# A change to a kernel

A Trainium2 kernel in Tile for eight cores. Each change is traced through the code before it is run; then its result is given, and at the end why.

## The inputs

From the reference program:

~~~python
kernel_name = 'mk_seq_preln_d1_jaxref_r8_70b0e6'
~~~

The reference program's inputs, by name, type and shape, before any split over the cores:

~~~text
L0_attn_x: bfloat16 [1, 1024, 256]
L0_attn_Wq: bfloat16 [256, 256]
L0_attn_bq: bfloat16 [256]
L0_attn_Wk: bfloat16 [256, 256]
L0_attn_bk: bfloat16 [256]
L0_attn_Wv: bfloat16 [256, 256]
L0_attn_bv: bfloat16 [256]
L0_attn_Wo: bfloat16 [256, 256]
L0_attn_bo: bfloat16 [256]
L0_ffn_gate_w: bfloat16 [256, 768]
L0_ffn_up_w: bfloat16 [256, 768]
L0_ffn_down_w: bfloat16 [768, 256]
L0_ffn_gate_scale: bfloat16 [768]
L0_ffn_up_scale: bfloat16 [768]
L0_ffn_down_scale: bfloat16 [256]
~~~

## The kernel

This version passes the check below.

~~~python
import numpy as np
import ml_dtypes
from contextlib import ExitStack
import concourse.bass as bass
from concourse import mybir
BF = mybir.dt.bfloat16
F32 = mybir.dt.float32
I16 = mybir.dt.int16
ALU = mybir.AluOpType
ACTF = mybir.ActivationFunctionType
G8 = [list(range(8))]
ALL8 = ("core_a", "core_b", "hbm")
NH, E, FI = 16, 256, 768
def input_shard_spec():
    return {"L0_attn_x": (None, ALL8, None)}
def _const_tables():
    hm = np.zeros((128, 8, 128), np.float32)
    for p in range(128):
        hm[p, p // 16] = 1.0
    d = np.arange(128) % 16
    theta = np.power(10000.0, -(d // 2 * 2).astype(np.float64) / 16.0).astype(np.float32)
    sign = np.where(d % 2 == 0, -1.0, 1.0)
    slot = np.arange(128)
    per = []
    for r in range(8):
        mask = (slot[:, None] <= 8 * np.arange(16)[None, :] + r).astype(np.float64)
        ang = ((128 * r + slot)[None, :].astype(np.float32) * theta[:, None]).astype(np.float64)
        per.append(np.concatenate([np.cos(ang), np.sin(ang) * sign[:, None], mask], axis=1))
    b = lambda a: a.astype(ml_dtypes.bfloat16)
    cen = (np.eye(256) - 1.0 / 256).reshape(2, 128, 256).transpose(1, 0, 2).reshape(128, 512)
    return b(np.concatenate([hm.reshape(128, 1024), cen], axis=1)), b(np.concatenate(per, axis=0))
def kernel(tc, ins, outs):
    nc = tc.nc
    out = outs[0]
    hm_np, tab_np = _const_tables()
    hm_d = nc.inline_tensor(hm_np, name="head_tab")
    tab_d = nc.inline_tensor(tab_np, name="core_tab")
    V, S, P, G, SP = nc.vector, nc.scalar, nc.tensor, nc.gpsimd, nc.sync
    with ExitStack() as st:
        sb = st.enter_context(tc.sbuf_pool(name="sb", bufs=1))
        ps = st.enter_context(tc.psum_pool(name="ps", bufs=1))
        T = lambda shape, dt, name: sb.tile(shape, dt, name=name)
        B = lambda bank, shape, dt, name, off=0: ps.tile(shape, dt, name=name, offset=2048 * bank + off)
        st.enter_context(tc.manual_schedule())
        x_sb = T([128, E], BF, "x_sb"); xq_sb = T([128, E], BF, "xq_sb")
        tab = T([128, 272], BF, "tab"); ident = T([128, 128], BF, "ident"); hmc = T([128, 1536], BF, "hmc")
        hmx = hmc[:, 0:1024].rearrange("p (h q) -> p h q", h=8)
        cen = hmc[:, 1024:1536].rearrange("p (t e) -> p t e", t=2)
        wk = T([128, 2, E], BF, "wk"); wq = T([128, 2, E], BF, "wq")
        wv = T([128, 2, E], BF, "wv"); wo = T([128, 2, E], BF, "wo")
        brow = T([128, 3, E], BF, "brow"); brs = T([128, 2, E], BF, "brs"); borow = T([1, E], BF, "borow"); dsrow = T([1, E], BF, "dsrow"); gsrow = T([1, 2, 128], BF, "gsrow")
        fw = T([128, 768], BF, "fw")
        wt = lambda n: ins[n][:, :].rearrange("(t p) e -> p t e", p=128)
        row = lambda n: ins[n][:].rearrange("(o f) -> o f", o=1)
        V.memset(brow[:], 0.0)
        SP.dma_start(out=x_sb[:], in_=ins["L0_attn_x"][0])
        S.dma_start(out=wq[:], in_=wt("L0_attn_Wq"))
        S.dma_start(out=wk[:], in_=wt("L0_attn_Wk"))
        for i, b in enumerate(("bq", "bk", "bv")):
            G.dma_start(out=brow[0:1, i, :], in_=row("L0_attn_" + b))
        pid = SP.partition_id()
        S.dma_start(out=wv[:], in_=wt("L0_attn_Wv"))
        SP.dma_start(out=tab[:], in_=tab_d[bass.ds(pid * 128, 128), :])
        SP.dma_start(out=hmc[:], in_=hm_d[:, :])
        ti = SP.snap(pid * 3 // 4)
        SP.dma_start(out=fw[:, 0:256].rearrange("p (k c) -> p k c", k=2), in_=wt("L0_ffn_gate_w").rearrange("p k (t c) -> t p k c", t=6)[bass.ds(ti, 1)].rearrange("o p k c -> (o p) k c"))
        SP.dma_start(out=fw[:, 256:512].rearrange("p (k c) -> p k c", k=2), in_=wt("L0_ffn_up_w").rearrange("p k (t c) -> t p k c", t=6)[bass.ds(ti, 1)].rearrange("o p k c -> (o p) k c"))
        SP.dma_start(out=fw[:, 512:768], in_=ins["L0_ffn_down_w"][bass.ds(ti * 128, 128), :])
        SP.dma_start(out=wo[:], in_=wt("L0_attn_Wo"))
        SP.dma_start(out=gsrow[:, 0, :], in_=row("L0_ffn_gate_scale")[:, bass.ds(ti * 128, 128)])
        SP.dma_start(out=gsrow[:, 1, :], in_=row("L0_ffn_up_scale")[:, bass.ds(ti * 128, 128)])
        SP.dma_start(out=dsrow[:], in_=row("L0_ffn_down_scale"))
        SP.dma_start(out=borow[:], in_=row("L0_attn_bo"))
        mask = tab[:, 256:272]
        dz = T([128, 512], BF, "dz"); V.memset(dz[:], 0.0)
        mhalf = T([128, 1], F32, "mhalf"); V.memset(mhalf[:], -0.5)
        dum = T([128, 1], F32, "dum")
        S.activation(dum[:], mhalf[:], ACTF.Exp)
        onef = T([128, 128], BF, "onef"); V.memset(onef[:], 1.0)
        ones = onef[0:1, :]
        G.affine_select(out=ident[:], in_=onef[:], compare_op=ALU.is_equal, fill=0.0, base=0, pattern=[[-1, 128]], channel_multiplier=1)
        vp = T([128, NH, 17], BF, "vp")
        V.memset(vp[:, :, 16:17], 1.0)
        Pt = [T([128, 8, 128], BF, "P%d" % R) for R in range(8)]
        V.memset(Pt[4][:, :, 0:64], 0.0)
        V.memset(brs[:], 0.0)
        for R in (1, 2):
            V.memset(Pt[R][:, :, 0:16 * R], 0.0)
        dmy = B(7, [128, 512], F32, "dmy")
        def spin(n, w=512, d=None):
            for _ in range(n):
                P.matmul((d or dmy)[:, 0:w], lhsT=dz[:, 0:128], rhs=dz[:, 0:w], start=True, stop=True)
        def ln_stats(src, nm):
            stt = T([128, 6], F32, nm + "s"); mv = T([128, 2], F32, nm + "mv")
            ve = T([128, 1], F32, nm + "ve"); rs = T([128, 1], F32, nm + "rs")
            V.bn_stats(stt[:], src)
            V.bn_aggr(mv[:], stt[:])
            V.tensor_scalar(ve[:], mv[:, 1:2], 1e-5, None, ALU.add)
            G.tensor_tensor(rs[:], ve[:], mhalf[:], ALU.pow)
            return mv, rs
        def ln_apply(dst, src, st_):
            V.tensor_scalar(dst, src, st_[0][:, 0:1], st_[1][:], ALU.subtract, ALU.mult)
        swp = lambda ap: ap.rearrange("p (i s) -> p i s", s=2)[:, :, ::-1]
        def w_transpose(p, w, t):
            for k in range(2):
                P.transpose(p[:, k, :], w[:, t, k * 128:(k + 1) * 128], ident[:])
        def bias_mm(p, bi, half):
            for s in range(2):
                P.matmul(p[:, s, :], lhsT=(brs if s else brow)[:, bi, half * 128:half * 128 + 128], rhs=onef[:], start=(s == 0), stop=False, skip_group_check=True)
        def proj(p, wT, half):
            for s in range(2):
                for k in range(2):
                    P.matmul(p[:, s, :], lhsT=wT[half][s][:, k, :], rhs=xnT[:, k, :], start=False, stop=(k == 1), skip_group_check=True)
        kg = [T([128, 8, 128], BF, "kg%d" % i) for i in range(2)]
        qg = [T([128, 128], BF, "qg%d" % i) for i in range(2)]
        vg = T([128, 8, NH * 17], BF, "vg")
        wgl = T([128, 8, 768], BF, "wgl")
        ccm = tc.collective(replica_groups=G8, shared_outs=[xq_sb[:], kg[0][:], qg[0][:], qg[1][:], kg[1][:], vg[:], wgl[:]], sems=7)
        cc = ccm.__enter__()
        sems = cc.sems
        waits = []
        def bcast(dst, src, **kw):
            i = len(waits)
            waits.append((sems[i], cc.remote_dma_broadcast_einops(dst, src, remote_sem=sems[i], **kw), dst))
        def acquire(*ids):
            for i in ids:
                cc.wait_inc(waits[i][0], waits[i][1], acquire=[waits[i][2]])
        wTs = {n: [[T([128, 2, 128], BF, "%sT%d%d" % (n, t, s)) for s in range(2)] for t in range(2)] for n in ("wq", "wk")}
        def evac_half(n, t, p):
            S.copy(wTs[n][t][0][:], p[:])
            S.copy(wTs[n][t][1][:].rearrange("p k (i s) -> p k i s", s=2), p[:].rearrange("p k (i s) -> p k i s", s=2)[:, :, :, ::-1])
        spin(5)
        stk = ln_stats(x_sb[:], "lnk")
        xn = T([128, E], BF, "xn"); xnT = T([128, 2, 128], BF, "xnT")
        ln_apply(xn[:], x_sb[:], stk)
        V.tensor_copy(brs[0:1].rearrange("p k (i s) -> p (k i) s", s=2), swp(brow[0:1, 0:2, :].rearrange("p k f -> p (k f)")))
        pwT = [B(i, [128, 2, 128], BF, "pw%d" % i) for i in range(4)]
        wl = (("wq", 0, wq), ("wk", 0, wk), ("wq", 1, wq), ("wk", 1, wk))
        def w_prep(i):
            n, t, w = wl[i]
            w_transpose(pwT[i], w, t)
            evac_half(n, t, pwT[i])
        w_prep(0)
        spin(1, 256)
        w_prep(1)
        w_prep(2)
        pq = [B(4, [128, 2, 128], F32, "pq0"), B(0, [128, 2, 128], F32, "pq1")]
        pk = [B(5, [128, 2, 128], F32, "pk0"), B(1, [128, 2, 128], F32, "pk1")]
        xp = B(6, [128, 2, 128], BF, "xp")
        for k in range(2):
            P.transpose(xp[:, k, :], xn[:, k * 128:(k + 1) * 128], ident[:])
        V.tensor_copy(xnT[:], xp[:])
        bcast(xq_sb[:], x_sb[:], rearrange="R (c S) f -> S (R c) f", sizes={"c": 16, "S": 8})
        for R in (3, 5):
            V.memset(Pt[R][:, :, 0:16 * R], 0.0)
        for R in (7, 6):
            G.memset(Pt[R][:, :, 0:16 * R], 0.0)
        w_prep(3)
        bias_mm(pq[0], 0, 0)
        bias_mm(pk[0], 1, 0)
        kT = [T([128, 128], BF, "kT%d" % i) for i in range(2)]
        qs = [T([128, 8, 16], BF, "qs%d" % i) for i in range(2)]
        t_ = {}
        def rmul(p, nm):
            t_[nm] = T([128, 2, 128], BF, "r" + nm)
            V.tensor_tensor(t_[nm][:], p[:], tab[:, 0:256].rearrange("p (s q) -> p s q", s=2), ALU.mult)
        def radd(dst, nm):
            r = (lambda ap: ap.rearrange("p (c s) -> p c s", s=8)) if nm[0] == "q" else (lambda ap: ap)
            V.tensor_tensor(dst, r(t_[nm][:, 0, :]), r(t_[nm][:, 1, :]), ALU.add)
        A2A = dict(rearrange="R p (S c) -> S p (R c)", sizes={"S": 8, "c": 16})
        qbd = [[T([128, 4, 128], BF, "qbd%d%d" % (i, g)) for g in range(2)] for i in range(2)]
        def expand(half):
            for hg in range(2):
                V.tensor_tensor(qbd[half][hg][:], qg[half][:].unsqueeze(1).broadcast_to([128, 4, 128]), hmx[:, 4 * hg:4 * hg + 4, :], ALU.mult)
        proj(pq[0], wTs["wq"], 0)
        rmul(pq[0], "q0")
        proj(pk[0], wTs["wk"], 0)
        rmul(pk[0], "k0")
        radd(qs[0][:].rearrange("p s c -> p c s"), "q0")
        radd(kT[0][:], "k0")
        bcast(qg[0][:], qs[0][:].rearrange("p s c -> p (s c)"), **A2A)
        bcast(kg[0][:], kT[0][:], repeat="R p f -> S p R f")
        wvT = T([128, 2, E], BF, "wvT"); woT = T([128, 2, E], BF, "woT"); woc = T([128, 2, E], BF, "woc")
        pwv = B(6, [128, 2, 2, 128], BF, "pwv")
        for t in range(2):
            w_transpose(pwv[:, t], wv, t)
        S.copy(wvT[:].rearrange("p k (t f) -> p t k f", t=2), pwv[:])
        bias_mm(pq[1], 0, 1)
        bias_mm(pk[1], 1, 1)
        proj(pq[1], wTs["wq"], 1)
        rmul(pq[1], "q1")
        proj(pk[1], wTs["wk"], 1)
        rmul(pk[1], "k1")
        pv = B(3, [128, E], F32, "pv")
        P.matmul(pv[:], lhsT=onef[:], rhs=brow[:, 2, :], start=True, stop=False)
        for k in range(2):
            P.matmul(pv[:], lhsT=xnT[:, k, :], rhs=wvT[:, k, :], start=False, stop=(k == 1))
        S.copy(vp[:, :, 0:16], pv[:].rearrange("p (h d) -> p h d", d=16))
        bcast(vg[:], vp[:].rearrange("p h d -> p (h d)"), repeat="R p f -> S p R f")
        acquire(1, 2)
        expand(0)
        radd(qs[1][:].rearrange("p s c -> p c s"), "q1")
        radd(kT[1][:], "k1")
        bcast(qg[1][:], qs[1][:].rearrange("p s c -> p (s c)"), **A2A)
        bcast(kg[1][:], kT[1][:], repeat="R p f -> S p R f")
        pwo = B(0, [128, 2, 2, 128], BF, "pwo"); pwc = B(1, [128, 2, E], F32, "pwc")
        for t in range(2):
            w_transpose(pwo[:, t], wo, t)
        for k in range(2):
            for t in range(2):
                P.matmul(pwc[:, k, :], lhsT=wo[:, t, k * 128:(k + 1) * 128], rhs=cen[:, t, :], start=(t == 0), stop=(t == 1))
        S.copy(woT[:].rearrange("p k (t f) -> p t k f", t=2), pwo[:])
        S.copy(woc[:], pwc[:])
        pgs = B(5, [128, 385], F32, "pgs")
        scl = T([128, 384], BF, "scl"); usb = T([128, 1], F32, "usb")
        P.matmul(pgs[:, 0:128], lhsT=ones, rhs=gsrow[:, 0, :], start=True, stop=True)
        P.matmul(pgs[:, 128:384], lhsT=ones, rhs=dsrow[:], start=True, stop=True)
        P.matmul(pgs[:, 384:385], lhsT=gsrow[:, 1, :], rhs=ones[:, 0:1], start=True, stop=True)
        V.tensor_copy(scl[:], pgs[:, 0:384])
        V.tensor_copy(usb[:], pgs[:, 384:385])
        acquire(0)
        px = B(7, [128, E], F32, "px")
        sx = T([128, 6], F32, "sx"); mx = T([128, 2], F32, "mx"); xbc = T([128, E], BF, "xbc")
        def x_bo(p):
            P.matmul(p, lhsT=ones, rhs=borow[:], start=True, stop=False)
            P.matmul(p, lhsT=ident[:], rhs=xq_sb[:], start=False, stop=True)
        x_bo(px[:])
        po = [B(6, [128, 8, 17], F32, "po0"), None]
        def po_zero(half):
            P.matmul(po[half][:].rearrange("p h d -> p (h d)"), lhsT=dz[:, 0:128], rhs=dz[:, 0:136], start=True, stop=True)
        fe = T([128, 768], BF, "fe"); fq = T([128, 768], BF, "fq")
        f2 = lambda t: t[:, 0:256].rearrange("p (k c) -> p k c", k=2)
        round_ops = [
            lambda: V.tensor_scalar(fe[:].bitcast(I16), fw[:].bitcast(I16), 0x7F80, None, ALU.bitwise_and),
            lambda: V.tensor_scalar(fe[:], fe[:], 2.0 ** -6, 24.0, ALU.max, ALU.mult),
            lambda: V.tensor_tensor(fw[:], fw[:], fe[:], ALU.add),
            lambda: V.tensor_tensor(fw[:], fw[:], fe[:], ALU.subtract),
            lambda: V.tensor_tensor(f2(fq), f2(fw), scl[:, 0:128].unsqueeze(1).broadcast_to([128, 2, 128]), ALU.mult),
            lambda: V.tensor_copy(fq[:, 256:512], fw[:, 256:512]),
            lambda: V.scalar_tensor_tensor(fq[:, 512:768], fw[:, 512:768], usb[:], scl[:, 128:384], ALU.mult, ALU.mult),
        ]
        chunks = [(0, c) for c in ((4,), (0,), (1, 7), (2, 6), (3, 5))] + [(1, c) for c in ((0,), (1, 7), (2, 6), (3, 5), (4,))]
        SLB = (4, 2, 0)
        sviews = {}
        def smm(c):
            half, Rs = chunks[c]
            one = Rs == (4,)
            Sp = B(SLB[c % 3], [128, 2, 256 if one else 512], F32, "S%d" % c)
            off = 0
            views = []
            for R in Rs:
                w = 128 - 16 * R
                for hg in range(2):
                    P.matmul(Sp[:, hg, off:off + 4 * w].rearrange("p (h q) -> p h q", h=4), lhsT=kg[half][:, R, :],
                             rhs=qbd[half][hg][:, :, 16 * R:], start=True, stop=True)
                views.append((R, Sp[:, :, off:off + 4 * w].rearrange("p g (h q) -> p g h q", h=4)))
                off += 4 * w
            sviews[c] = views
        def exps(c):
            for R, v in sviews[c]:
                S.activation(Pt[R][:, :, 16 * R:].rearrange("p (g h) q -> p g h q", g=2), v, ACTF.Exp, scale=0.25)
        def masks(c):
            for R, v in sviews[c]:
                dg = Pt[R][:, :, 16 * R:16 * R + 16]
                V.tensor_tensor(dg, dg, mask.unsqueeze(1).broadcast_to([128, 8, 16]), ALU.mult)
        def scores(c):
            smm(c); exps(c); masks(c)
        def pvs(c):
            half, Rs = chunks[c]
            for R in Rs:
                for h in range(8):
                    P.matmul(po[half][:, h, :], lhsT=Pt[R][:, h, :], rhs=vg[:, R, (half * 8 + h) * 17:(half * 8 + h + 1) * 17],
                             start=False, stop=True, skip_group_check=True)
        oT = T([128, 2, 128], BF, "oT")
        def normalise(half):
            rd = T([128, 8], F32, "rd%d" % half); on = T([128, 8, 16], BF, "on%d" % half)
            V.reciprocal(rd[:], po[half][:, :, 16])
            V.tensor_tensor(on[:], po[half][:, :, 0:16], rd[:].unsqueeze(2).broadcast_to([128, 8, 16]), ALU.mult)
            return on
        def o_transpose(half, on):
            P.transpose(op[half], on[:].rearrange("p h d -> p (h d)"), ident[:])
            V.tensor_copy(oT[:, half, :], op[half])
        scores(0)
        V.bn_stats(sx[:], px[:])
        V.bn_aggr(mx[:], sx[:])
        V.tensor_scalar(xbc[:], px[:], mx[:, 0:1], None, ALU.subtract)
        scores(1)
        po_zero(0)
        round_ops[0](); round_ops[1]()
        scores(2)
        acquire(4)
        expand(1)
        acquire(3)
        scores(3)
        pvs(0)
        round_ops[2]()
        acquire(5)
        scores(4)
        pvs(1)
        round_ops[3]()
        scores(5)
        pvs(2)
        for f in round_ops[4:]:
            f()
        po[1] = B(7, [128, 8, 17], F32, "po1")
        po_zero(1)
        bcast(wgl[:], fq[:], repeat="R p f -> S p R f")
        scores(6)
        pvs(3)
        acquire(6)
        ccm.__exit__(None, None, None)
        yg = T([128, 8, E], BF, "yg")
        cc2 = st.enter_context(tc.collective(replica_groups=G8, shared_outs=[yg[32 * a:32 * a + 32] for a in range(4)], sems=4))
        smm(7)
        exps(7)
        pvs(4)
        on0 = normalise(0)
        masks(7)
        smm(8)
        exps(8)
        t6 = B(6, [128, 512], F32, "t6")
        op = [t6[:, 256:320].bitcast(BF), None]
        pw = t6[:, 0:256]
        pvs(5)
        o_transpose(0, on0)
        masks(8)
        scores(9)
        pc = B(5, [128, 2, 128], F32, "pc")
        pvs(6)
        x_bo(pw)
        def x1c(lhs, rhs, first=False, last=False):
            for k in range(2):
                P.matmul(pc[:, k, :], lhsT=lhs[:, k * 128:k * 128 + 128], rhs=rhs, start=first and k == 0, stop=last, skip_group_check=True)
        x1c(xbc, ident[:], first=True)
        pvs(7)
        P.matmul(pw, lhsT=oT[:, 0, :], rhs=woT[:, 0, :], start=False, stop=True, skip_group_check=True)
        x1c(woc[:, 0], oT[:, 0, :])
        pvs(8)
        S.activation(dum[:], Pt[4][:, 0, 127:128], ACTF.Silu)
        pvs(9)
        dmy = B(1, [128, 512], F32, "dmy1")
        op[1] = B(4, [128, 128], BF, "op1")[:]
        spin(2, 512, dmy)
        on1 = normalise(1)
        o_transpose(1, on1)
        spin(1, 512, dmy)
        P.matmul(pw, lhsT=oT[:, 1, :], rhs=woT[:, 1, :], start=False, stop=True, skip_group_check=True)
        x1c(woc[:, 1], oT[:, 1, :], last=True)
        spin(1, 512, dmy)
        hT = T([128, 2, 128], BF, "hT")
        S.copy(hT[:], pc[:])
        rs2 = ln_stats(pw, "ln2")[1]
        wsl = (wgl[:, 0:3:2], wgl[:, 3:5], wgl[:, 6:7], wgl[:, 7:8])
        fbank, tbank = (2, 3, 0, 1), (4, 5, 7, 2)
        y = T([128, E], BF, "y")
        pgu = []
        for g, w in enumerate(wsl):
            n = w.shape[1]
            pgu.append(B(fbank[g], [128, 2, n, 128], F32, "pgu%d" % g))
            for u in range(2):
                for k in range(2):
                    P.matmul(pgu[g][:, u], lhsT=hT[:, k, :], rhs=w[:, :, u * 256 + k * 128:u * 256 + (k + 1) * 128], start=(k == 0), stop=(k == 1))
        sgs, pfs = [], []
        for g, w in enumerate(wsl):
            n = w.shape[1]
            sg = T([128, n, 128], F32, "sg%d" % g); f = T([128, n, 128], BF, "f%d" % g)
            S.activation(sg[:], pgu[g][:, 0], ACTF.Silu, scale=rs2[:])
            V.scalar_tensor_tensor(f[:], pgu[g][:, 1], rs2[:], sg[:], ALU.mult, ALU.mult)
            sgs.append(f)
        def f_transpose(g):
            n = wsl[g].shape[1]
            pf = B(tbank[g], [128, n, 128], BF, "pf%d" % g); fT = T([128, n, 128], BF, "fT%d" % g)
            for t in range(n):
                P.transpose(pf[:, t, :], sgs[g][:, t, :], ident[:])
            (S.copy if g < 3 else V.tensor_copy)(fT[:], pf[:])
            pfs.append(fT)
        def down(g):
            for t in range(wsl[g].shape[1]):
                P.matmul(pw, lhsT=pfs[g][:, t, :], rhs=wsl[g][:, t, 512:768], start=False, stop=True, skip_group_check=True)
        f_transpose(0)
        f_transpose(1)
        f_transpose(2)
        down(0)
        f_transpose(3)
        down(1)
        down(2)
        down(3)
        ys = [T([128, E], BF, "y%d" % a) for a in range(4)]
        i2 = []
        for a in range(4):
            rows = slice(32 * a, 32 * a + 32)
            (S.copy if a % 2 else V.tensor_copy)(ys[a][rows], pw[rows])
            i2.append(cc2.remote_dma_broadcast_einops(yg[rows], ys[a][rows, :], remote_sem=cc2.sems[a], repeat="R p f -> S p R f"))
        for a in range(4):
            rows = slice(32 * a, 32 * a + 32)
            cc2.wait_inc(cc2.sems[a], i2[a], acquire=[yg[rows]])
            SP.dma_start(out=out[0, 256 * a:256 * a + 256, :].rearrange("(j r) e -> j (r e)", r=8), in_=yg[rows].rearrange("p r e -> p (r e)"))
~~~

## The check

Each version is built for the chip and then run in the instruction-level simulator with its race detector on. The run must end, and the outputs must be finite and agree with the reference within bounds. A version can fail by a data race, a semaphore race, a deadlock, NaN or inf, wrong values, a read of memory that it has not written, or a refusal by the build. The simulator fills memory that was never written with NaN and refuses most reads of bytes that still belong to an earlier tile. Tile gives a tile its slot at its first write; tiles of one tag take their slots in the order in which the code first writes them, while other ready work may be reordered; a deadlock over slots is found when the kernel is built. The race detector takes semaphore waits and drains, with what follows from them, as order. Queue order serves between TensorE's matmuls and transposes, except in the row-tile case below; on another engine it does not order a compute instruction's write after an earlier compute instruction's read, whatever the distance. It also counts as data races, when nothing orders them, two engines on one PSUM bank and 32-partition quadrant, reads included; two matmuls from different row tiles of one tiling mode into one bank and quadrant; and two Pool instructions in which different Q7 cores both read or both write the same 16 partitions, the cores being counted from each operand's start partition. A wait on an engine's compute instruction covers its earlier compute instructions. Most reads of SBUF or PSUM bytes last written under another tensor's name are refused, padding included.

## Change 1, to the kernel above

~~~diff
--- before.py
+++ after.py
@@ -8,6 +8,7 @@
 I16 = mybir.dt.int16
 ALU = mybir.AluOpType
 ACTF = mybir.ActivationFunctionType
+NORM2_MAX = 240.0 ** 2
 G8 = [list(range(8))]
 ALL8 = ("core_a", "core_b", "hbm")
 NH, E, FI = 16, 256, 768
@@ -28,11 +29,13 @@
         per.append(np.concatenate([np.cos(ang), np.sin(ang) * sign[:, None], mask], axis=1))
     b = lambda a: a.astype(ml_dtypes.bfloat16)
     cen = (np.eye(256) - 1.0 / 256).reshape(2, 128, 256).transpose(1, 0, 2).reshape(128, 512)
-    return b(np.concatenate([hm.reshape(128, 1024), cen], axis=1)), b(np.concatenate(per, axis=0))
+    shm = np.where(np.arange(1031)[None, :] - 7 <= 8 * slot[:, None], 0.0, -1e30)
+    return b(shm), b(np.concatenate([hm.reshape(128, 1024), cen], axis=1)), b(np.concatenate(per, axis=0))
 def kernel(tc, ins, outs):
     nc = tc.nc
     out = outs[0]
-    hm_np, tab_np = _const_tables()
+    shm_np, hm_np, tab_np = _const_tables()
+    shm_d = nc.inline_tensor(shm_np, name="shifted_mask")
     hm_d = nc.inline_tensor(hm_np, name="head_tab")
     tab_d = nc.inline_tensor(tab_np, name="core_tab")
     V, S, P, G, SP = nc.vector, nc.scalar, nc.tensor, nc.gpsimd, nc.sync
@@ -72,6 +75,8 @@
         SP.dma_start(out=dsrow[:], in_=row("L0_ffn_down_scale"))
         SP.dma_start(out=borow[:], in_=row("L0_attn_bo"))
         mask = tab[:, 256:272]
+        negm = T([128, 1024], BF, "negm")
+        SP.dma_start(out=negm[:], in_=shm_d[:, bass.ds(7 - pid, 1024)])
         dz = T([128, 512], BF, "dz"); V.memset(dz[:], 0.0)
         mhalf = T([128, 1], F32, "mhalf"); V.memset(mhalf[:], -0.5)
         dum = T([128, 1], F32, "dum")
@@ -115,7 +120,8 @@
         qg = [T([128, 128], BF, "qg%d" % i) for i in range(2)]
         vg = T([128, 8, NH * 17], BF, "vg")
         wgl = T([128, 8, 768], BF, "wgl")
-        ccm = tc.collective(replica_groups=G8, shared_outs=[xq_sb[:], kg[0][:], qg[0][:], qg[1][:], kg[1][:], vg[:], wgl[:]], sems=7)
+        ng = T([128, 8, 32], BF, "ng")
+        ccm = tc.collective(replica_groups=G8, shared_outs=[xq_sb[:], kg[0][:], qg[0][:], qg[1][:], kg[1][:], vg[:], ng[:], wgl[:]], sems=8)
         cc = ccm.__enter__()
         sems = cc.sems
         waits = []
@@ -203,6 +209,9 @@
         radd(kT[1][:], "k1")
         bcast(qg[1][:], qs[1][:].rearrange("p s c -> p (s c)"), **A2A)
         bcast(kg[1][:], kT[1][:], repeat="R p f -> S p R f")
+        nrm = T([128, 32], BF, "nrm"); sq = [T([128, 128], BF, "sq%d" % i) for i in range(4)]
+        for i, v in enumerate((kT[0][:], kT[1][:], qs[0][:].rearrange("p s c -> p (s c)"), qs[1][:].rearrange("p s c -> p (s c)"))):
+            G.tensor_tensor(sq[i][:], v, v, ALU.mult)
         pwo = B(0, [128, 2, 2, 128], BF, "pwo"); pwc = B(1, [128, 2, E], F32, "pwc")
         for t in range(2):
             w_transpose(pwo[:, t], wo, t)
@@ -234,9 +243,10 @@
             lambda: V.tensor_scalar(fe[:].bitcast(I16), fw[:].bitcast(I16), 0x7F80, None, ALU.bitwise_and),
             lambda: V.tensor_scalar(fe[:], fe[:], 2.0 ** -6, 24.0, ALU.max, ALU.mult),
             lambda: V.tensor_tensor(fw[:], fw[:], fe[:], ALU.add),
-            lambda: V.tensor_tensor(fw[:], fw[:], fe[:], ALU.subtract),
+            lambda: (G.tensor_tensor(fw[:, 0:256], fw[:, 0:256], fe[:, 0:256], ALU.subtract),
+                     G.tensor_tensor(fw[:, 512:768], fw[:, 512:768], fe[:, 512:768], ALU.subtract),
+                     G.tensor_tensor(fq[:, 256:512], fw[:, 256:512], fe[:, 256:512], ALU.subtract)),
             lambda: V.tensor_tensor(f2(fq), f2(fw), scl[:, 0:128].unsqueeze(1).broadcast_to([128, 2, 128]), ALU.mult),
-            lambda: V.tensor_copy(fq[:, 256:512], fw[:, 256:512]),
             lambda: V.scalar_tensor_tensor(fq[:, 512:768], fw[:, 512:768], usb[:], scl[:, 128:384], ALU.mult, ALU.mult),
         ]
         chunks = [(0, c) for c in ((4,), (0,), (1, 7), (2, 6), (3, 5))] + [(1, c) for c in ((0,), (1, 7), (2, 6), (3, 5), (4,))]
@@ -272,6 +282,40 @@
                     P.matmul(po[half][:, h, :], lhsT=Pt[R][:, h, :], rhs=vg[:, R, (half * 8 + h) * 17:(half * 8 + h + 1) * 17],
                              start=False, stop=True, skip_group_check=True)
         oT = T([128, 2, 128], BF, "oT")
+        def safe_attention():
+            sm = T([128, 1024], F32, "sm"); pb = T([128, 1024], BF, "pb"); pbT = T([128, 8, 128], BF, "pbT")
+            rm = T([128, 1], F32, "rm"); nb = T([128, 1], F32, "nb")
+            for half in range(2):
+                pof = B(3, [128, 8, 17], F32, "pof%d" % half)
+                P.matmul(pof[:].rearrange("p h d -> p (h d)"), lhsT=dz[:, 0:128], rhs=dz[:, 0:136], start=True, stop=True)
+                for h in range(8):
+                    Sf = B(0, [128, 1024], F32, "Sf%d%d" % (half, h))
+                    for b in range(2):
+                        P.matmul(Sf[:, 512 * b:512 * b + 512], lhsT=qbd[half][h // 4][:, h % 4, :],
+                                 rhs=kg[half][:, 4 * b:4 * b + 4, :].rearrange("p r k -> p (r k)"), start=True, stop=True)
+                    for b in range(2):
+                        V.tensor_tensor(sm[:, 512 * b:512 * b + 512], Sf[:, 512 * b:512 * b + 512], negm[:, 512 * b:512 * b + 512], ALU.add)
+                    V.tensor_reduce(rm[:], sm[:], mybir.AxisListType.X, ALU.max)
+                    V.tensor_scalar(nb[:], rm[:], -0.25, None, ALU.mult)
+                    S.activation(pb[:], sm[:], ACTF.Exp, bias=nb[:], scale=0.25)
+                    ptf = B(2, [128, 8, 128], BF, "ptf%d%d" % (half, h))
+                    for R in range(8):
+                        P.transpose(ptf[:, R, :], pb[:, 128 * R:128 * R + 128], ident[:])
+                    V.tensor_copy(pbT[:], ptf[:])
+                    for R in range(8):
+                        P.matmul(pof[:, h, :], lhsT=pbT[:, R, :], rhs=vg[:, R, (half * 8 + h) * 17:(half * 8 + h + 1) * 17],
+                                 start=False, stop=True, skip_group_check=True)
+                rd = T([128, 8], F32, "rdf%d" % half); on = T([128, 8, 16], BF, "onf%d" % half)
+                V.reciprocal(rd[:], pof[:, :, 16])
+                V.tensor_tensor(on[:], pof[:, :, 0:16], rd[:].unsqueeze(2).broadcast_to([128, 8, 16]), ALU.mult)
+                opf = B(4, [128, 128], BF, "opf%d" % half)
+                P.transpose(opf[:], on[:].rearrange("p h d -> p (h d)"), ident[:])
+                V.tensor_copy(oT[:, half, :], opf[:])
+            x_bo(pw)
+            x1c(xbc, ident[:], first=True)
+            for half in range(2):
+                P.matmul(pw, lhsT=oT[:, half, :], rhs=woT[:, half, :], start=False, stop=True, skip_group_check=True)
+                x1c(woc[:, half], oT[:, half, :], last=half == 1)
         def normalise(half):
             rd = T([128, 8], F32, "rd%d" % half); on = T([128, 8, 16], BF, "on%d" % half)
             V.reciprocal(rd[:], po[half][:, :, 16])
@@ -286,6 +330,11 @@
         V.tensor_scalar(xbc[:], px[:], mx[:, 0:1], None, ALU.subtract)
         scores(1)
         po_zero(0)
+        pn = B(7, [128, 32], F32, "pn")
+        for i in range(4):
+            P.matmul(pn[:, 8 * i:8 * i + 8], lhsT=sq[i][:], rhs=hmx[:, :, 0], start=True, stop=True)
+        V.tensor_copy(nrm[:], pn[:])
+        bcast(ng[:], nrm[:], repeat="R p f -> S p R f")
         round_ops[0](); round_ops[1]()
         scores(2)
         acquire(4)
@@ -308,6 +357,19 @@
         scores(6)
         pvs(3)
         acquire(6)
+        nm = T([128, 32], BF, "nm"); nmx = T([16, 2], F32, "nmx"); okf = T([16, 1], BF, "okf"); thr = T([16, 1], F32, "thr")
+        flag = T([1, 1], mybir.dt.int32, "flag")
+        V.memset(thr[:], NORM2_MAX)
+        V.tensor_reduce(nm[:], ng[:].rearrange("p r c -> p c r"), mybir.AxisListType.X, ALU.max)
+        ptn = B(2, [16, 2, 128], BF, "ptn")
+        for i in range(2):
+            P.transpose(ptn[:, i, :], nm[:, 16 * i:16 * i + 16], ident[:])
+        V.tensor_reduce(nmx[:], ptn[:], mybir.AxisListType.X, ALU.max)
+        V.scalar_tensor_tensor(okf[:], nmx[:, 0:1], nmx[:, 1:2], thr[:], ALU.mult, ALU.is_le)
+        pfl = B(2, [1, 1], F32, "pfl")
+        P.matmul(pfl[:], lhsT=okf[:], rhs=onef[0:16, 0:1], start=True, stop=True)
+        V.tensor_copy(flag[:], pfl[:])
+        acquire(7)
         ccm.__exit__(None, None, None)
         yg = T([128, 8, E], BF, "yg")
         cc2 = st.enter_context(tc.collective(replica_groups=G8, shared_outs=[yg[32 * a:32 * a + 32] for a in range(4)], sems=4))
@@ -338,6 +400,7 @@
         pvs(8)
         S.activation(dum[:], Pt[4][:, 0, 127:128], ACTF.Silu)
         pvs(9)
+        fl = nc.values_load(flag[:], engines=[mybir.EngineType.PE, mybir.EngineType.Activation, mybir.EngineType.DVE], min_val=0, max_val=16)
         dmy = B(1, [128, 512], F32, "dmy1")
         op[1] = B(4, [128, 128], BF, "op1")[:]
         spin(2, 512, dmy)
@@ -346,13 +409,14 @@
         spin(1, 512, dmy)
         P.matmul(pw, lhsT=oT[:, 1, :], rhs=woT[:, 1, :], start=False, stop=True, skip_group_check=True)
         x1c(woc[:, 1], oT[:, 1, :], last=True)
-        spin(1, 512, dmy)
+        with tc.If(fl < 16, preferred_fallthrough_block=False):
+            safe_attention()
+        spin(1, 512, B(1, [128, 512], F32, "dmy2"))
         hT = T([128, 2, 128], BF, "hT")
         S.copy(hT[:], pc[:])
         rs2 = ln_stats(pw, "ln2")[1]
         wsl = (wgl[:, 0:3:2], wgl[:, 3:5], wgl[:, 6:7], wgl[:, 7:8])
         fbank, tbank = (2, 3, 0, 1), (4, 5, 7, 2)
-        y = T([128, E], BF, "y")
         pgu = []
         for g, w in enumerate(wsl):
             n = w.shape[1]
~~~

### Trace

1. The diff in order.
 - The constant NORM2_MAX = 57600 is added.
 - `_const_tables` also returns a mask table `shm` [128, 1031].
 - `negm` [128, 1024] bf16 is loaded by an SP DMA at column `7 - pid`.
 - `ng` [128, 8, 32] joins `shared_outs`, and sems go from 7 to 8.
 - Four Pool products `sq[i]` and `nrm` are added.
 - `round_ops[3]` becomes three Pool subtracts, and the `tensor_copy` entry is gone.
 - `safe_attention` is defined on banks 0 to 6.
 - `pn` in bank 7 feeds a broadcast of `nrm`.
 - After `acquire(6)` come a reduction, `ptn` and `pfl` in bank 2, `flag`, and then `acquire(7)`.
 - `values_load` and `tc.If` are added, the last spin takes a new tile `dmy2`, and the unused `y` is removed.

2. Mask table. Do the slice and the causal rule agree? Entry j is 0 when j - 7 <= 8*slot. With j = k + 7 - pid this is k <= 8*slot + pid. The x broadcast `(c S)` gives core S the token 8*(16R + c) + S in slot 16R + c, so the rule matches. `slot` is defined before `shm`. Starts run from 0 (pid 7) to 7 (pid 0), and 7 + 1024 = 1031, so the last column is in bounds. Subtracting `pid` from a constant is an expression form whose support the printed lines do not show.

3. Semaphore indices. `i = len(waits)` numbers the broadcasts in code order: xq 0, qg0 1, kg0 2, vg 3, qg1 4, kg1 5, ng 6, wgl 7. The ng broadcast comes after `scores(1)`, and wgl after `po_zero(1)`. `acquire(6)` therefore takes ng and `acquire(7)` takes wgl. All eight are acquired before `ccm.__exit__`, one semaphore per destination.

4. `sq` on Pool. Inputs and output are SBUF [128, 128] bf16 starting at partition 0, so each Q7 core stays on its own sixteen partitions. PSUM is not involved. The sources kT and qs are written by `radd` above and never rewritten.

5. Rounding. Does the shorter list still fit its callers? Indices 0 and 1, then 2, then 3 are called, then `round_ops[4:]`, which is now the f2 multiply and the down multiply. Columns 256:512 of fq come directly from the Pool subtract of fw and fe, the same bf16 value that was previously copied. Columns 0:256 and 512:768 of fw are subtracted before entries 4 and 5 read them. All of fq is written before `bcast(wgl[:], fq[:])`. The crossing from Vector to Pool and back runs through named tiles, whose dependencies Tile tracks.

6. `pn` in bank 7. Who held the bank? `px` did, last read by the `xbc` instruction before `scores(1)`. Next comes `pn`, read by `V.tensor_copy(nrm[:], pn[:])`, and only later `po1`. Four matmuls write columns 0:8, 8:16, 16:24 and 24:32, each with start and stop. The Trainium skill's PSUM page says a first matmul clears the bank's bits and not its data, so the earlier columns survive. All 32 columns are written before the read. `hmx[:, :, 0]` is [128, 8], one indicator column per head.

7. Can that chain block? The TensorE queue waits at `pn` for Pool's `sq`, whose inputs come from `radd` on Vector, issued long before. Vector then waits for `pn` and goes on to `round_ops[0]`. No arrow returns to a later instruction. Every core sends ng before waiting for it, so cores do not block each other.

8. The flag. `nm` is a max over the eight cores, [128, 32]. Each transpose takes [128, 16] and gives [16, 128] bf16, matching the input dtype. `ptn` is 512 bytes in bank 2. Bank 2's earlier holder was S4, chunk 4 with c%3 = 1, read by `exps(4)` well before. The next is S7 in banks 2 and 3, after `flag` is copied. `pfl` follows `ptn` in the same bank after the reduction reads it. Row h of `nmx` holds k in column 0 and q in column 1: columns 0:16 of nrm are kT halves 0 and 1, and 16:32 are qs halves 0 and 1, so the heads line up. `okf` has a [16, 1] fp32 pointer scalar and all operands start at partition 0. The final matmul sums sixteen ones into 16, and `flag` as int32 lies within `max_val=16`.

9. Is a bf16 output of `tensor_reduce` refused as low-precision accumulation? The operation is max, which accumulates no rounding, and its inputs are already bf16. The builder's own check is not printed. The positional order axis, operation is used identically at all three calls.

10. `values_load` and the branch. The register goes to PE, Activation and DVE, and `safe_attention` issues only P, S and V instructions, so no engine in the body lacks the condition. `flag` was written by Vector much earlier, under its own name. How Tile joins the semaphores of a branch not taken is outside the printed lines; its tracking of all semaphores covers the join.

11. Banks inside the branch. `Sf` takes 4096 bytes, banks 0 and 1; `ptf` 2048 bytes, bank 2; `pof` bank 3; `opf` bank 4; pc stays in bank 5 and pw in bank 6. Does Sf collide with the spin tile in bank 1? `dmy1` has its last spin before the branch, and the spin after it uses a new `dmy2`, so no overwritten name is reused. S8 (banks 0 and 1), S7 (2 and 3), S9 and `op1` (4) are read before.

12. The body by hand. At half 0, head 0, two 512-column matmuls fill banks 0 and 1. Vector adds `negm` with one PSUM input. The maximum, scaled by -0.25, is the bias of Exp, so every exponent is at most 0 and masked keys give 0. Eight transposes fill `ptf`, and eight matmuls accumulate on columns 0:17 of `pof`, already zeroed by a start matmul over 136 columns. Heads 1 to 7 and half 1 repeat with fresh names. `x_bo(pw)` and `x1c(xbc, ..., first=True)` restart pw and pc, and both halves are added once. Either branch leaves pw and pc complete and finite.

13. Space. New SBUF is about 2048 + 512 + 1024 + 4096 + 2048 + 2048 bytes plus small tiles, near 12 KiB per partition, while the largest older tiles are 12288 (wgl) and 16384 (all of Pt). The sum stays far below 208 KiB.

14. Weighing. No definite fault appears in shapes, names, bank lifetimes or indices. The riskiest new access is bank 1, shared by Sf and the spins across the branch, closed by `B(1, [128, 512], F32, "dmy2")`. What remains open is the builder's handling of the branch inside an open collective and of `7 - pid`. The forecast is a pass, with a build refusal as the main alternative.

Verdict before the run: it passes the check (chance of passing: 71 in 100).

### Result

The version passed the check.

## Why change 1 passed

A near version deadlocked:

~~~text
concourse.bass_interp.DeadlockException: Deadlock detected!
Tile Sf00_638 (needed by I-630, BassTileConditionalBlock from kernel.py::412) is waiting for a slot of tag 'offset=0 bytes=4096 bufs=1 align_bytes=32' of pool 'ps' (bufs=1); live tiles on the bytes of that tag's free slots: dmy1_616.
If tiles on the same bytes must be live at the same time, give one of them other bytes, for example with offset= or a larger ring window.
Core 0, ins I-1080, InstMatmult from kernel.py::97 deadlocked waiting for instruction I-630, BassTileConditionalBlock from kernel.py::412 to start in instruction I-1080
[cut]
~~~

From that version to this one:

~~~diff
--- before.py
+++ after.py
@@ -412,5 +412,5 @@
         with tc.If(fl < 16, preferred_fallthrough_block=False):
             safe_attention()
-        spin(1, 512, dmy)
+        spin(1, 512, B(1, [128, 512], F32, "dmy2"))
         hT = T([128, 2, 128], BF, "hT")
         S.copy(hT[:], pc[:])
@@ -418,5 +418,4 @@
         wsl = (wgl[:, 0:3:2], wgl[:, 3:5], wgl[:, 6:7], wgl[:, 7:8])
         fbank, tbank = (2, 3, 0, 1), (4, 5, 7, 2)
-        y = T([128, E], BF, "y")
         pgu = []
         for g, w in enumerate(wsl):
~~~

The place most likely to break is PSUM bank 1. `safe_attention` places `Sf` with `B(0, [128, 1024], F32, ...)`, which is 4096 bytes, so it covers banks 0 and 1. The spin tile is `B(1, [128, 512], F32, "dmy1")`, all of bank 1.

The deciding rule comes from the message: a tile cannot get its slot while another live tile holds its bytes. A tile stays live until its last access.

In the near version `spin(1, 512, dmy)` followed the `tc.If`, so `dmy1` outlived the branch. The message shows the cycle: `Sf00_638`, needed by the conditional block I-630, waits for `dmy1_616`, while matmul I-1080 waits for I-630 to start. The message places I-1080 at line 97, the matmul inside `spin`, and the only spin after the block is this one, so the last access that would release `dmy1` waits for the block.

Here that spin writes `B(1, [128, 512], F32, "dmy2")`. The last access to `dmy1` is then the spin just after `o_transpose(1, on1)`, before the branch. `Sf00` can take banks 0 and 1, and `dmy2` gets its slot only at its first write, after the block.

The earlier occupants `S8` and, for the other banks, `S7`, `S9` and `op1` are read before the branch. The near version's deadlock was found while building, so it gave no program. The pass shows nothing about a chip.

The trace in hindsight. Step 11 decided it: it asked whether `Sf` meets the spin tile in bank 1 and closed the question with the last `dmy1` spin before the branch and the new name `dmy2`. That is the exact line the near version lacked. Recounted against the code, one phrase is too wide: step 12 says that the later heads repeat with fresh names, which holds for `Sf` and `ptf`, and only per half for `pof`, `rd`, `on` and `opf`, while `sm`, `pb`, `pbT`, `rm` and `nb` are allocated once and rewritten for every head. The forecast does not turn on it. Steps 9 and 10 left the max reduction's bf16 output and the join to unprinted builder behaviour, and step 2 left `7 - pid` open. The result shows that the build accepts these forms in this kernel. Step 10's words about tracking at the join were a guess rather than a reading. Whether the simulator's inputs ever took the arm is not shown, so the numerical result of `safe_attention` is not run as far as the print tells.

To carry over. When a conditional block is inserted among uses of a PSUM tile, check that no tile on bytes which the arm's own tiles need is accessed again after the block. Give the later use a new tile, so that the old one is released before the block starts.
